# A change to a kernel

A Trainium2 kernel in Tile for eight cores. Each change is traced through the code before it is run; then its result is given, and at the end why.

## The inputs

From the reference program:

~~~python
kernel_name = 'mk_seq_postln_d1_jaxref_r4_78abd4'
~~~

The reference program's inputs, by name, type and shape, before any split over the cores:

~~~text
L0_attn_x: bfloat16 [8, 1024, 256]
L0_attn_c_attn_w: bfloat16 [768, 256]
L0_attn_c_attn_b: bfloat16 [768]
L0_attn_q2l_w: bfloat16 [32, 16]
L0_attn_q2l_b: bfloat16 [32]
L0_attn_kv2l_w: bfloat16 [32, 16]
L0_attn_kv2l_b: bfloat16 [32]
L0_attn_l2o_w: bfloat16 [16, 32]
L0_attn_l2o_b: bfloat16 [16]
L0_attn_wqk_w: bfloat16 [32, 32]
L0_attn_wqk_b: bfloat16 [32]
L0_attn_cproj_w: bfloat16 [256, 256]
L0_attn_cproj_b: bfloat16 [256]
L0_ffn_gate_w: bfloat16 [256, 8]
L0_ffn_w1: bfloat16 [8, 256, 512]
L0_ffn_b1: bfloat16 [8, 512]
L0_ffn_ln1_g: bfloat16 [8, 512]
L0_ffn_ln1_b: bfloat16 [8, 512]
L0_ffn_w2: bfloat16 [8, 512, 256]
L0_ffn_b2: bfloat16 [8, 256]
L0_ffn_ln_g: bfloat16 [256]
L0_ffn_ln_b: bfloat16 [256]
~~~

## The kernel

This version passes the check below. Lines that stand in the diff are not repeated here, as marked.

~~~python
import ml_dtypes
import numpy as np
# ... lines 3 to 9 stand in the diff
ALU = mybir.AluOpType
ACTF = mybir.ActivationFunctionType
AX = mybir.AxisListType
T, C, H, HD, L = 1024, 256, 16, 16, 32
NT = 8
E, DH = 8, 512
SCALE = L ** -0.5
# ... lines 17 to 24 stand in the diff
    ident = np.eye(128, dtype=np.float32)
    m16 = (p[:, None] // 16 == np.arange(8)[None, :]).astype(np.float32)
    m32 = (p[:, None] // 32 == np.arange(4)[None, :]).astype(np.float32)
    R = np.zeros((32, 32), np.float32)
    for i in range(16):
        R[2 * i, 2 * i + 1] = -1.0
        R[2 * i + 1, 2 * i] = 1.0
    Rbd = np.kron(np.eye(4, dtype=np.float32), R)
    rep4 = np.zeros((128, 128), np.float32)
    rep4[:32] = np.tile(np.eye(32, dtype=np.float32), (1, 4))
    sel = np.zeros((128, 8, 128), np.float32)
    for e in range(8):
# ... lines 37 to 43 stand in the diff
    sin = np.repeat(np.sin(fr), 2, -1).T
    cs = np.stack([np.tile(cos, (4, 1)), np.tile(sin, (4, 1))], 1).astype(bf)
    return small, cs
def kernel(tc, ins, outs):
    nc = tc.nc
    out = outs[0]
    V, S, PE, G, SY = nc.vector, nc.scalar, nc.tensor, nc.gpsimd, nc.sync
    g = lambda n: (lambda t: t[tuple(slice(None) for _ in t.shape)])(ins["L0_" + n])
    small_np, cs_np = _tables()
# ... lines 53 to 64 stand in the diff
        def mps(shape, dt=F32, name="m"):
            return ps_m.tile(shape, dt, name=name, tag="m")
        xt = cst.tile([128, NT, C], BF, name="xt")
        xsrc = g("attn_x")[0].rearrange("(t p) c -> p t c", p=128)
        tab = cst.tile([128, NS], BF, name="tab")
        cw = cst.tile([128, 6, C], BF, name="cw")
        SY.dma_start(out=tab[:], in_=small_d[:, :])
        SY.dma_start(out=cw[:], in_=g("attn_c_attn_w").rearrange("(c p) k -> p c k", p=128))
        SY.dma_start(out=xt[:, 0:2, :], in_=xsrc[:, 0:2, :])
        q2l = cst.tile([32, 16], BF, name="q2l")
        kv2l = cst.tile([32, 16], BF, name="kv2l")
        l2o = cst.tile([16, 32], BF, name="l2o")
        wqk = cst.tile([32, 32], BF, name="wqk")
        S.dma_start(out=q2l[:], in_=g("attn_q2l_w")[:, :])
        S.dma_start(out=kv2l[:], in_=g("attn_kv2l_w")[:, :])
        S.dma_start(out=l2o[:], in_=g("attn_l2o_w")[:, :])
        S.dma_start(out=wqk[:], in_=g("attn_wqk_w")[:, :])
        cs = cst.tile([128, 2, T], BF, name="cs")
        S.dma_start(out=cs[:], in_=cs_d[:, :, :])
        cb = cst.tile([128, 6], BF, name="cb")
        colb = cst.tile([32, 4], BF, name="colb")
        with nc.allow_non_contiguous_dma(reason="small bias columns"):
            G.dma_start(out=cb[:], in_=g("attn_c_attn_b").rearrange("(c p) -> p c", p=128))
            for k, n in enumerate(["attn_q2l_b", "attn_kv2l_b", "attn_wqk_b"]):
                G.dma_start(out=colb[:, k:k + 1], in_=g(n).unsqueeze(1))
            G.dma_start(out=colb[0:16, 3:4], in_=g("attn_l2o_b").unsqueeze(1))
        SY.dma_start(out=xt[:, 2:8, :], in_=xsrc[:, 2:8, :])
        cpw = cst.tile([128, 2, C], BF, name="cpw")
        SY.dma_start(out=cpw[:], in_=g("attn_cproj_w").rearrange("(c p) k -> p c k", p=128))
        rows = cst.tile([128, C], BF, name="rows")
        V.memset(rows[:], 0.0)
# ... lines 96 to 120 stand in the diff
        m32 = tab[:, o:o + 4]; o += 4
# ... lines 122 to 130 stand in the diff
                            in1=mask.unsqueeze(2).to_broadcast([128, n, w]), op=ALU.mult)
            return t
        def rep_transpose(src, rows_, width, reps, name):
            r = wk.tile([rows_, reps, width], BF, name="rp" + name, tag="rp")
            V.tensor_copy(out=r[:], in_=src.unsqueeze(1).to_broadcast([rows_, reps, width]))
            p = mps([reps * width, rows_], BF, name="rt" + name)
            PE.transpose(p[:], r[:].rearrange("p a b -> p (a b)"), ident[0:rows_, 0:rows_])
            return p, r
        pq, _ = rep_transpose(q2l[:], 32, 16, 8, "q")
        bdq = blockdiag(pq[:], 8, 32, m16, "bdq")
        pk, kvrep = rep_transpose(kv2l[:], 32, 16, 8, "k")
        bdk = blockdiag(pk[:], 8, 32, m16, "bdk")
        pr = mps([32, 16])
        PE.matmul(pr[:], lhsT=RT[0:32, :], rhs=kv2l[:], start=True, stop=True)
        kv2lR = cst.tile([32, 16], BF, name="kv2lR")
        V.tensor_copy(out=kv2lR[:], in_=pr[:])
        pkr, _ = rep_transpose(kv2lR[:], 32, 16, 8, "kr")
        bdkR = blockdiag(pkr[:], 8, 32, m16, "bdkR")
        pw, _ = rep_transpose(wqk[:], 32, 32, 4, "w")
        wbd = blockdiag(pw[:], 4, 32, m32, "wbd")
        wbd2 = wbd[:].rearrange("p a b -> p (a b)")
        pwr = mps([128, 128])
        PE.matmul(pwr[:], lhsT=Rbd, rhs=wbd2, start=True, stop=True)
        wbdR = cst.tile([128, 128], BF, name="wbdR")
        V.tensor_copy(out=wbdR[:], in_=pwr[:])
        pl = mps([32, 16], BF)
        PE.transpose(pl[:], l2o[:], ident[0:16, 0:16])
        l2oT = cst.tile([32, 16], BF, name="l2oT")
        V.tensor_copy(out=l2oT[:], in_=pl[:])
        l2oTr = cst.tile([32, 8, 16], BF, name="l2oTr")
        V.tensor_copy(out=l2oTr[:], in_=l2oT[:].unsqueeze(1).to_broadcast([32, 8, 16]))
        kvrep2 = cst.tile([32, 8, 16], BF, name="kvrep2")
        V.tensor_copy(out=kvrep2[:], in_=kv2l[:].unsqueeze(1).to_broadcast([32, 8, 16]))
        pM = mps([128, 16])
        PE.matmul(pM[:], lhsT=kvrep2[:].rearrange("p a b -> p (a b)"), rhs=l2oT[:], start=True, stop=True)
        bdM = blockdiag(pM[:], 8, 16, m16, "bdM")
        bdM2 = bdM[:].rearrange("p a b -> p (a b)")
        bias = cst.tile([128, 3, 4], F32, name="bias")
        for which, bd, rc0, colk in ((0, bdq, 0, 0), (1, bdk, 2, 1), (2, bdkR, 2, 1)):
            pb = mps([128, 4])
            bd2 = bd[:].rearrange("p a b -> p (a b)")
            if which == 2:
                prb = mps([32, 1])
                PE.matmul(prb[:], lhsT=RT[0:32, :], rhs=colb[:, 1:2], start=True, stop=True)
                rb = cst.tile([32, 1], BF, name="rb")
                V.tensor_copy(out=rb[:], in_=prb[:])
                bcol = rb[:]
            else:
                bcol = colb[:, colk:colk + 1]
            for grp in range(4):
                PE.matmul(pb[:, grp:grp + 1], lhsT=bd2[:, (grp % 2) * 128:(grp % 2) * 128 + 128],
                          rhs=cb[:, rc0 + grp // 2:rc0 + grp // 2 + 1], start=True, stop=False, skip_group_check=True)
                PE.matmul(pb[:, grp:grp + 1], lhsT=rep4[0:32, :], rhs=bcol, start=False, stop=True, skip_group_check=True)
            V.tensor_copy(out=bias[:, which, :], in_=pb[:])
        bwq = cst.tile([128, 1], F32, name="bwq")
        pbw = mps([128, 1])
        PE.matmul(pbw[:], lhsT=rep4[0:32, :], rhs=colb[:, 2:3], start=True, stop=True)
        V.tensor_copy(out=bwq[:], in_=pbw[:])
        rep16 = cst.tile([16, 8, 16], BF, name="rep16")
        V.tensor_copy(out=rep16[:], in_=ident[0:16, 0:16].unsqueeze(1).to_broadcast([16, 8, 16]))
        pcy = mps([128, 2])
        for rc in range(2):
            PE.matmul(pcy[:, rc:rc + 1], lhsT=bdM2, rhs=cb[:, 4 + rc:5 + rc], start=True, stop=False, skip_group_check=True)
            PE.matmul(pcy[:, rc:rc + 1], lhsT=l2oTr[:].rearrange("p a b -> p (a b)"), rhs=colb[:, 1:2], start=False, stop=False, skip_group_check=True)
            PE.matmul(pcy[:, rc:rc + 1], lhsT=rep16[:].rearrange("p a b -> p (a b)"), rhs=colb[0:16, 3:4], start=False, stop=True, skip_group_check=True)
        cy = cst.tile([128, 2], F32, name="cy")
        V.tensor_copy(out=cy[:], in_=pcy[:])
        cyb = cst.tile([128, 2, 128], BF, name="cyb")
        V.tensor_copy(out=cyb[:], in_=cy[:].unsqueeze(2).to_broadcast([128, 2, 128]))
        cpT = cst.tile([128, 2, C], BF, name="cpT")
        for ic in range(2):
            pt = mps([128, C], BF)
            for oc in range(2):
                PE.transpose(pt[:, oc * 128:oc * 128 + 128], cpw[:, oc, ic * 128:ic * 128 + 128], ident)
            V.tensor_copy(out=cpT[:, ic, :], in_=pt[:])
# ... lines 206 to 212 stand in the diff
        for nm, bd, rc0 in (("q", bdq, 0), ("k", bdk, 2), ("r", bdkR, 2)):
            A[nm] = cst.tile([128, 2, 512], BF, name="A" + nm)
            for ic in range(2):
                pa = ps_s.tile([128, 512], F32, name="pa", tag="s")
                for rc in range(2):
                    PE.matmul(pa[:, rc * 256:rc * 256 + 256], lhsT=cw[:, rc0 + rc, ic * 128:ic * 128 + 128],
                              rhs=bd[:].rearrange("p a b -> p (a b)"), start=True, stop=True, skip_group_check=True)
                S.copy(out=A[nm][:, ic, :], in_=pa[:])
        Mv = cst.tile([128, 2, 256], BF, name="Mv")
        for ic in range(2):
            pa = ps_s.tile([128, 256], F32, name="pa", tag="s")
            for rc in range(2):
# ... lines 225 to 231 stand in the diff
        G.memset(qz[:].rearrange("p a b c d -> p (a b c d)"), 0.0)
        V.memset(va[:, :, :, 16:17], 1.0)
        def project(t0, n):
            N = n * 128
            ts = slice(t0 * 128, t0 * 128 + N)
            for ic in range(2):
                p = mps([128, N], BF)
                for k in range(n):
                    PE.transpose(p[:, k * 128:k * 128 + 128], xt[:, t0 + k, ic * 128:ic * 128 + 128], ident)
                V.tensor_copy(out=xT[:, ic, ts], in_=p[:])
            for grp in range(4):
                gs = slice(grp * 128, grp * 128 + 128)
                prods = {}
                for nm in ("q", "k", "r"):
                    p = mps([128, N])
                    for ic in range(2):
                        PE.matmul(p[:], lhsT=A[nm][:, ic, gs], rhs=xT[:, ic, ts], start=(ic == 0), stop=(ic == 1))
                    prods[nm] = p
                    if nm == "q":
                        qc = wk.tile([128, N], BF, name="qc", tag="qc")
                        qs = wk.tile([128, N], BF, name="qs", tag="qs")
                        V.scalar_tensor_tensor(out=qc[:], in0=p[:], scalar=bias[:, 0, grp:grp + 1], in1=cs[:, 0, ts], op0=ALU.add, op1=ALU.mult)
                        V.scalar_tensor_tensor(out=qs[:], in0=p[:], scalar=bias[:, 0, grp:grp + 1], in1=cs[:, 1, ts], op0=ALU.add, op1=ALU.mult)
                    else:
                        ci = 0 if nm == "k" else 1
                        kc = wk.tile([128, N], BF, name="kc" + nm, tag="kc" + nm)
                        V.scalar_tensor_tensor(out=kc[:], in0=p[:], scalar=bias[:, 1 + ci, grp:grp + 1], in1=cs[:, ci, ts], op0=ALU.add, op1=ALU.mult)
                        prods[nm] = kc
                G.tensor_tensor(out=kT[:, grp, ts], in0=prods["k"][:], in1=prods["r"][:], op=ALU.add)
                pf = mps([128, N])
                PE.matmul(pf[:], lhsT=wbd2, rhs=qc[:], start=True, stop=False)
                PE.matmul(pf[:], lhsT=wbdR[:], rhs=qs[:], start=False, stop=True)
                qf = wk.tile([128, N], BF, name="qf", tag="qf")
                V.tensor_scalar(out=qf[:], in0=pf[:], scalar1=bwq[:, 0:1], scalar2=None, op0=ALU.add)
                for r in range(4):
                    eng = V if r < 2 else G
                    eng.tensor_copy(out=qz[32 * r:32 * r + 32, grp, t0:t0 + n, r, :],
                                    in_=qf[32 * r:32 * r + 32, :].rearrange("p (a b) -> p a b", a=n))
            for k in range(n):
                p = mps([128, 256])
                for ic in range(2):
# ... lines 273 to 295 stand in the diff
            for j in range(i + 1):
                for u in range(2):
                    ps = ps_s.tile([128, 2, 512], F32, name="ps", tag="s")
                    for c in range(2):
                        grp = 2 * u + c
                        PE.matmul(ps[:, c, :], lhsT=kT[:, grp, j * 128:j * 128 + 128],
                                  rhs=qz[:, grp, i].rearrange("p a b -> p (a b)"), start=True, stop=True)
                    P = pp.tile([128, 8, 128], BF, name="P", tag="P")
                    S.activation(out=P[:], in_=ps[:].rearrange("p c (a b) -> p (c a) b", a=4), func=ACTF.Exp, scale=SCALE, bias=shiftc[:, 0:1])
                    if j == i:
                        G.affine_select(out=P[:], in_=P[:], pattern=[[0, 8], [1, 128]], compare_op=ALU.is_ge,
                                        fill=0.0, base=0, channel_multiplier=-1)
                    for k in range(8):
                        h = 8 * u + k
                        PE.matmul(O[:, h * VW:h * VW + VW], lhsT=P[:, k, :], rhs=va[:, j, h, :],
# ... lines 311 to 319 stand in the diff
            y = wk.tile([128, H, HD], BF, name="y", tag="y")
            V.tensor_tensor(out=y[:], in0=O3[:, :, 0:16], in1=rl[:].unsqueeze(2).to_broadcast([128, H, HD]), op=ALU.mult)
            y2 = y[:].rearrange("p h d -> p (h d)")
            pt = mps([128, 2, 128], BF)
            for fc in range(2):
                PE.transpose(pt[:, fc, :], y2[:, fc * 128:fc * 128 + 128], ident)
            yT = wk.tile([128, 2, 128], BF, name="yT", tag="yT")
            V.tensor_copy(out=yT[:], in_=pt[:])
            pz = mps([128, C])
            for fc in range(2):
                PE.matmul(pz[:], lhsT=yT[:, fc, :], rhs=cpT[:, fc, :], start=(fc == 0), stop=(fc == 1))
            xc = wk.tile([128, C], F32, name="xc", tag="xc")
            G.tensor_tensor(out=xc[:], in0=xt[:, i, :], in1=crow[:], op=ALU.add)
            r = wk.tile([128, C], F32, name="r", tag="r")
# ... lines 334 to 357 stand in the diff
            V.max_index(out=i8[:], in_max=m8[:], in_values=lg[:])
            fi = wk.tile([128, 2], F32, name="fi", tag="fi")
            V.tensor_copy(out=fi[:], in_=i8[:, 0:2])
# ... lines 361 to 429 stand in the diff
            cc.wait_inc(recv, 16, acquire=[every[:]])
        for r in range(8):
            SY.dma_start(out=out[r].rearrange("(t p) c -> p t c", p=128), in_=every[:, r, :].rearrange("p (t c) -> p t c", t=NT))
~~~

## The check

Each version is built for the chip and then run in the instruction-level simulator with its race detector on. The run must end, and the outputs must be finite and agree with the reference within bounds. A version can fail by a data race, a semaphore race, a deadlock, NaN or inf, wrong values, a read of memory that it has not written, or a refusal by the build. The simulator fills memory that was never written with NaN and refuses most reads of bytes that still belong to an earlier tile. Tile gives a tile its slot at its first write; tiles of one tag take their slots in the order in which the code first writes them, while other ready work may be reordered; a deadlock over slots is found when the kernel is built.

## Change 1, to the kernel above

~~~diff
--- before.py
+++ after.py
@@ -3,7 +3,6 @@
 import concourse.bass as bass
 import concourse.tile as tile
 from concourse import mybir
-from concourse.kernels.custom_comms.mesh import tile_mesh_allgather_device
 BF = mybir.dt.bfloat16
 F32 = mybir.dt.float32
 U32 = mybir.dt.uint32
@@ -17,8 +16,15 @@
 SHIFT = 20.0
 EPS = 1e-5
 VW = 17
+CHUNKS = ((0, 1, 2, 3, 4, 5, 6, 7),)
+R8 = ("core_a", "core_b", "hbm")
 def input_shard_spec():
-    return {"L0_attn_x": (("core_a", "core_b", "hbm"), None, None)}
+    return {
+        "L0_attn_x": (R8, None, None),
+        "L0_ffn_w1": (R8, None, None),
+        "L0_ffn_b1": (R8, None),
+        "L0_ffn_ln1_g": (R8, None),
+    }
 def _tables():
     bf = ml_dtypes.bfloat16
     p = np.arange(128)
@@ -37,7 +43,13 @@
         sel[e, e, :] = 1.0
     RT = np.zeros((128, 32), np.float32)
     RT[:32] = R.T
-    small = np.concatenate([ident, m16, m32, Rbd, rep4, RT, sel.reshape(128, -1)], 1).astype(bf)
+    tri = (p[:, None] < p[None, :]).astype(np.float32)
+    on = np.ones((128, 128), np.float32)
+    neg0 = np.zeros((128, 128), np.float32)
+    neg0[0] = -1.0 / 256
+    sel1 = np.zeros((128, 128), np.float32)
+    sel1[1] = 1.0
+    small = np.concatenate([ident, m16, m32, Rbd, rep4, RT, sel[:, 0], tri, on, on / 256, neg0, sel1], 1).astype(bf)
     inv = 1.0 / 10000.0 ** (np.arange(0, L, 2, dtype=np.float32) / L)
     fr = np.outer(np.arange(T, dtype=np.float32), inv)
     cos = np.repeat(np.cos(fr), 2, -1).T
@@ -53,12 +65,11 @@
     small_d = nc.inline_tensor(small_np, "smalltab")
     cs_d = nc.inline_tensor(cs_np, "cstab")
     NS = small_np.shape[1]
-    cp = tc.alloc_tile_pool(name="cp", bufs=1) if False else None
     from contextlib import ExitStack
     with ExitStack() as st:
         cst = st.enter_context(tc.sbuf_pool(name="cst", bufs=1))
         wk = st.enter_context(tc.sbuf_pool(name="wk", bufs=2))
-        pp = st.enter_context(tc.sbuf_pool(name="pp", bufs=4))
+        pp = st.enter_context(tc.sbuf_pool(name="pp", bufs=3))
         ps_s = st.enter_context(tc.psum_pool(name="ps_s", bufs=2))
         ps_o = st.enter_context(tc.psum_pool(name="ps_o", bufs=2))
         ps_m = st.enter_context(tc.psum_pool(name="ps_m", bufs=2))
@@ -96,25 +107,23 @@
         G.dma_start(out=rows[0:1, :], in_=g("attn_cproj_b").unsqueeze(0))
         gw = cst.tile([128, 2, E], BF, name="gw")
         G.dma_start(out=gw[:], in_=g("ffn_gate_w").rearrange("(c p) e -> p c e", p=128))
-        w1 = cst.tile([128, E, 2, DH], BF, name="w1")
+        w1 = cst.tile([128, 2, DH], BF, name="w1")
+        g1 = cst.tile([128, DH], BF, name="g1")
+        b1 = cst.tile([1, DH], BF, name="b1")
         w2 = cst.tile([128, E, 4, C], BF, name="w2")
-        b1 = cst.tile([128, DH], BF, name="b1")
-        b2 = cst.tile([128, C], BF, name="b2")
-        V.memset(b1[:], 0.0)
-        V.memset(b2[:], 0.0)
-        G.dma_start(out=b1[0:8, :], in_=g("ffn_b1")[:, :])
-        G.dma_start(out=b2[0:8, :], in_=g("ffn_b2")[:, :])
-        g1 = cst.tile([128, E, DH], BF, name="g1")
         be1 = cst.tile([128, E, DH], BF, name="be1")
         gf = cst.tile([128, C], BF, name="gf")
         bfi = cst.tile([128, C], BF, name="bfi")
-        G.dma_start(out=g1[:], in_=g("ffn_ln1_g").flatten().partition_broadcast(128).rearrange("p (e h) -> p e h", e=E))
-        G.dma_start(out=be1[:], in_=g("ffn_ln1_b").flatten().partition_broadcast(128).rearrange("p (e h) -> p e h", e=E))
-        G.dma_start(out=gf[:], in_=g("ffn_ln_g").partition_broadcast(128))
-        G.dma_start(out=bfi[:], in_=g("ffn_ln_b").partition_broadcast(128))
+        SY.dma_start(out=w1[:], in_=g("ffn_w1")[0].rearrange("(c p) h -> p c h", p=128))
+        SY.dma_start(out=g1[:], in_=g("ffn_ln1_g")[0].partition_broadcast(128))
+        SY.dma_start(out=b1[:], in_=g("ffn_b1"))
+        V.memset(be1[:], 0.0)
         for e in range(E):
-            SY.dma_start(out=w1[:, e], in_=g("ffn_w1")[e].rearrange("(c p) h -> p c h", p=128))
             SY.dma_start(out=w2[:, e], in_=g("ffn_w2")[e].rearrange("(c p) d -> p c d", p=128))
+        SY.dma_start(out=be1[1:2, :, 0:C], in_=g("ffn_b2").unsqueeze(0))
+        SY.dma_start(out=be1[0:1], in_=g("ffn_ln1_b").unsqueeze(0))
+        SY.dma_start(out=gf[:], in_=g("ffn_ln_g").partition_broadcast(128))
+        SY.dma_start(out=bfi[:], in_=g("ffn_ln_b").partition_broadcast(128))
         o = 0
         ident = tab[:, 0:128]; o = 128
         m16 = tab[:, o:o + 8]; o += 8
@@ -122,9 +131,67 @@
         Rbd = tab[:, o:o + 128]; o += 128
         rep4 = tab[:, o:o + 128]; o += 128
         RT = tab[:, o:o + 32]; o += 32
-        sel = tab[:, o:o + 1024].rearrange("p (e k) -> p e k", e=8)
+        sel0 = tab[:, o:o + 128]; o += 128
+        tri = tab[:, o:o + 128]; o += 128
+        ones = tab[:, o:o + 128]; o += 128
+        ones256 = tab[:, o:o + 128]; o += 128
+        neg0 = tab[:, o:o + 128]; o += 128
+        sel1 = tab[:, o:o + 128]; o += 128
         neghalf = cst.tile([128, 1], F32, name="neghalf")
         V.memset(neghalf[:], -0.5)
+        xsd, yd = [], []
+        for c, ch in enumerate(CHUNKS):
+            xsd.append(tc.dram_tile([8 * 128 * len(ch), C], BF, name="xsd%d" % c))
+            yd.append(tc.dram_tile([(2 * len(ch) + 7) * 128, C], BF, name="yd%d" % c))
+        zero = cst.tile([128, 512], BF, name="zero")
+        V.memset(zero[:], 0.0)
+        for d in xsd:
+            n = d.shape[0] * C // (128 * 512)
+            SY.dma_start(out=d[:].flatten().rearrange("(n p f) -> p n f", p=128, f=512), in_=zero[:].unsqueeze(1).to_broadcast([128, n, 512]))
+        def prep_expert():
+            wmine = cst.tile([128, 1408], BF, name="wmine")
+            wc = cst.tile([128, 2, DH], BF, name="wc")
+            b1p = cst.tile([128, DH], BF, name="b1p")
+            V.memset(b1p[:], 0.0)
+            for k in range(3):
+                src = b1[:] if k == 2 else w1[:, k, :]
+                n = 1 if k == 2 else 128
+                dst = b1p[0:1, :] if k == 2 else wc[:, k, :]
+                sm = wk.tile([128, 1], F32, name="sm", tag="sm")
+                V.tensor_reduce(out=sm[0:n], in_=src, op=ALU.add, axis=AX.X)
+                mn = wk.tile([128, 1], F32, name="mn", tag="mn")
+                V.tensor_scalar(out=mn[0:n], in0=sm[0:n], scalar1=1.0 / DH, scalar2=None, op0=ALU.mult)
+                V.tensor_scalar(out=dst, in0=src, scalar1=mn[0:n, 0:1], scalar2=None, op0=ALU.subtract)
+            pr_ = mps([128, DH])
+            PE.matmul(pr_[:], lhsT=ones256, rhs=wc[:, 0, :], start=True, stop=False)
+            PE.matmul(pr_[:], lhsT=ones256, rhs=wc[:, 1, :], start=False, stop=False)
+            PE.matmul(pr_[:], lhsT=neg0, rhs=b1p[:], start=False, stop=True)
+            wp = cst.tile([128, 2, DH], BF, name="wp")
+            for k in range(2):
+                V.scalar_tensor_tensor(out=wp[:, k, :], in0=pr_[:], scalar=-1.0, in1=wc[:, k, :], op0=ALU.mult, op1=ALU.add)
+                G.tensor_tensor(out=wmine[:, k * DH:k * DH + DH], in0=wp[:, k, :], in1=g1[:], op=ALU.mult)
+            pT = mps([128, 4, C], BF)
+            for hc in range(4):
+                for k in range(2):
+                    PE.transpose(pT[:, hc, k * 128:k * 128 + 128], wp[:, k, hc * 128:hc * 128 + 128], ident)
+            wpT = cst.tile([128, 4, C], BF, name="wpT", tag="wc")
+            V.tensor_copy(out=wpT[:], in_=pT[:])
+            pG = mps([128, 3, 128])
+            for hc in range(4):
+                PE.matmul(pG[:, 0:2, :].rearrange("p a b -> p (a b)"), lhsT=wpT[:, hc, 0:128], rhs=wpT[:, hc, :],
+                          start=(hc == 0), stop=(hc == 3), skip_group_check=True)
+            for hc in range(4):
+                PE.matmul(pG[:, 2, :], lhsT=wpT[:, hc, 128:256], rhs=wpT[:, hc, 128:256],
+                          start=False, stop=(hc == 3), skip_group_check=True)
+            V.tensor_scalar(out=wmine[:, 1024:1152], in0=pG[:, 0, :], scalar1=1.0 / DH, scalar2=None, op0=ALU.mult)
+            V.tensor_scalar(out=wmine[:, 1152:1280], in0=pG[:, 1, :], scalar1=2.0 / DH, scalar2=None, op0=ALU.mult)
+            V.tensor_scalar(out=wmine[:, 1280:1408], in0=pG[:, 2, :], scalar1=1.0 / DH, scalar2=None, op0=ALU.mult)
+            wall = cst.tile([128, 8, 1408], BF, name="wall")
+            with tc.collective(replica_groups=[list(range(8))], shared_outs=[wall[:]], sems=1) as cc:
+                (recv,) = cc.sems
+                cc.remote_dma_broadcast_einops(wall[:], wmine[:], remote_sem=recv, repeat="R p f -> S p R f")
+                cc.wait_inc(recv, 16, acquire=[wall[:]])
+            return wall
         def blockdiag(src_rep, n, w, mask, name):
             t = cst.tile([128, n, w], BF, name=name)
             V.tensor_tensor(out=t[:], in0=src_rep.unsqueeze(1).to_broadcast([128, n, w]),
@@ -206,7 +273,7 @@
         pcr = mps([128, C])
         PE.matmul(pcr[:], lhsT=cyb[:, 0, :], rhs=cpT[:, 0, :], start=True, stop=False)
         PE.matmul(pcr[:], lhsT=cyb[:, 1, :], rhs=cpT[:, 1, :], start=False, stop=False)
-        PE.matmul(pcr[:], lhsT=sel[:, 0, :], rhs=rows[:], start=False, stop=True)
+        PE.matmul(pcr[:], lhsT=sel0, rhs=rows[:], start=False, stop=True)
         crow = cst.tile([128, C], F32, name="crow")
         V.tensor_copy(out=crow[:], in_=pcr[:])
         A = {}
@@ -225,7 +292,7 @@
                 PE.matmul(pa[:, rc * 128:rc * 128 + 128], lhsT=cw[:, 4 + rc, ic * 128:ic * 128 + 128], rhs=bdM2,
                           start=True, stop=True, skip_group_check=True)
             S.copy(out=Mv[:, ic, :], in_=pa[:])
-        xT = cst.tile([128, 2, T], BF, name="xT")
+        xT = cst.tile([128, 2, T], BF, name="xT", tag="xTm")
         kT = cst.tile([128, 4, T], BF, name="kT")
         qz = cst.tile([128, 4, NT, 4, 128], BF, name="qz", tag="big")
         va = cst.tile([128, NT, H, VW], BF, name="va")
@@ -273,23 +340,42 @@
                     PE.matmul(p[:], lhsT=xT[:, ic, (t0 + k) * 128:(t0 + k + 1) * 128], rhs=Mv[:, ic, :], start=(ic == 0), stop=(ic == 1))
                 V.tensor_copy(out=va[:, t0 + k, :, 0:16], in_=p[:].rearrange("p (h d) -> p h d", h=H))
         x1 = cst.tile([128, NT, C], F32, name="x1")
-        x1T = cst.tile([128, 2, T], BF, name="x1T")
-        cmb = cst.tile([128, NT, 128], BF, name="cmb")
-        cmbf = cst.tile([128, NT, E], F32, name="cmbf")
-        V.memset(cmb[:], 0.0)
+        x1b = cst.tile([128, NT, C], F32, name="x1b")
+        shiftc = cst.tile([128, 1], F32, name="shiftc")
+        V.memset(shiftc[:], -SHIFT)
+        ebase = cst.tile([128, 1], F32, name="ebase")
+        V.memset(ebase[:], float(np.e))
         iota8 = cst.tile([128, 8], F32, name="iota8")
-        for k in range(8):
-            V.memset(iota8[:, k:k + 1], float(k))
+        G.iota(iota8[:], pattern=[[1, 8]], base=0, channel_multiplier=0, allow_small_or_imprecise_dtypes=True)
+        iotam = cst.tile([128, 24], F32, name="iotam")
+        G.iota(iotam[:], pattern=[[1, 24]], base=0, channel_multiplier=0, allow_small_or_imprecise_dtypes=True)
+        thr = cst.tile([128, 8], F32, name="thr")
+        G.iota(thr[:], pattern=[[128, 8]], base=0, channel_multiplier=0, allow_small_or_imprecise_dtypes=True)
+        lem = cst.tile([128, 8, 8], F32, name="lem")
+        V.tensor_tensor(out=lem[:], in0=iota8[:].unsqueeze(1).to_broadcast([128, 8, 8]),
+                        in1=iota8[:].unsqueeze(2).to_broadcast([128, 8, 8]), op=ALU.is_le)
+        wgt = cst.tile([128, NT, 2], F32, name="wgt")
+        ohs = cst.tile([128, NT, 2, 8], F32, name="ohs")
+        psel = cst.tile([128, NT, 2], F32, name="psel")
+        runs = cst.tile([128, len(CHUNKS), 8], BF, name="runs")
+        V.memset(runs[:], 0.0)
+        pgs = mps([128, E])
+        for fc in range(2):
+            PE.matmul(pgs[:], lhsT=ones, rhs=gw[:, fc, :], start=(fc == 0), stop=(fc == 1))
+        gsum = cst.tile([128, E], F32, name="gsum")
+        V.tensor_copy(out=gsum[:], in_=pgs[:])
+        def rstd(var, n, name):
+            ve = wk.tile([128, n], F32, name="ve" + name, tag="ve" + name)
+            G.tensor_scalar(out=ve[:], in0=var, scalar1=EPS, scalar2=None, op0=ALU.add)
+            rs = wk.tile([128, n], F32, name="rs" + name, tag="rs" + name)
+            G.tensor_tensor(out=rs[:], in0=ve[:], in1=neghalf[:].to_broadcast([128, n]), op=ALU.pow)
+            return rs
         def layernorm_stats(src, name):
             stt = wk.tile([128, 6], F32, name="st" + name, tag="st")
             mv = wk.tile([128, 2], F32, name="mv" + name, tag="mv")
             V.bn_stats(out=stt[:], in_=src)
             V.bn_aggr(out=mv[:], in_=stt[:])
-            ve = wk.tile([128, 1], F32, name="ve" + name, tag="ve")
-            G.tensor_scalar(out=ve[:], in0=mv[:, 1:2], scalar1=EPS, scalar2=None, op0=ALU.add)
-            rs = wk.tile([128, 1], F32, name="rs" + name, tag="rs")
-            G.tensor_tensor(out=rs[:], in0=ve[:], in1=neghalf[:], op=ALU.pow)
-            return mv, rs
+            return mv, rstd(mv[:, 1:2], 1, name)
         def attention(i):
             O = ps_o.tile([128, H * VW], F32, name="O", tag="o")
             first = True
@@ -311,9 +397,9 @@
                                   start=first, stop=(j == i), skip_group_check=True)
                         first = False
             return O
-        shiftc = cst.tile([128, 1], F32, name="shiftc")
-        V.memset(shiftc[:], -SHIFT)
-        def post(i, O):
+        def post(i, O, wall):
+            ci = [c for c, ch in enumerate(CHUNKS) if i in ch][0]
+            cap = 128 * len(CHUNKS[ci])
             O3 = O[:].rearrange("p (h d) -> p h d", h=H)
             rl = wk.tile([128, H], F32, name="rl", tag="rl")
             V.reciprocal(out=rl[:], in_=O3[:, :, 16])
@@ -334,24 +420,23 @@
             V.tensor_tensor(out=r[:], in0=pz[:], in1=xc[:], op=ALU.add)
             mv, rs = layernorm_stats(r[:], "a")
             V.tensor_scalar(out=x1[:, i, :], in0=r[:], scalar1=mv[:, 0:1], scalar2=rs[:, 0:1], op0=ALU.subtract, op1=ALU.mult)
-            xb = wk.tile([128, C], BF, name="xb", tag="xb")
-            V.tensor_copy(out=xb[:], in_=x1[:, i, :])
+            G.tensor_tensor(out=x1b[:, i, :], in0=x1[:, i, :], in1=bfi[:], op=ALU.add)
+            xh = wk.tile([128, C], BF, name="xh", tag="xh")
+            V.tensor_scalar(out=xh[:], in0=x1[:, i, :], scalar1=1.0, scalar2=None, op0=ALU.add)
             xlo = wk.tile([128, C], BF, name="xlo", tag="xlo")
-            V.tensor_tensor(out=xlo[:], in0=x1[:, i, :], in1=xb[:], op=ALU.subtract)
+            V.scalar_tensor_tensor(out=xlo[:], in0=x1[:, i, :], scalar=1.0, in1=xh[:], op0=ALU.add, op1=ALU.subtract)
             pt2 = mps([128, 2, 2, 128], BF)
             for fc in range(2):
-                PE.transpose(pt2[:, 0, fc, :], xb[:, fc * 128:fc * 128 + 128], ident)
+                PE.transpose(pt2[:, 0, fc, :], xh[:, fc * 128:fc * 128 + 128], ident)
                 PE.transpose(pt2[:, 1, fc, :], xlo[:, fc * 128:fc * 128 + 128], ident)
-            V.tensor_copy(out=x1T[:, :, i * 128:i * 128 + 128], in_=pt2[:, 0])
-            xlT = wk.tile([128, 2, 128], BF, name="xlT", tag="xlT")
-            V.tensor_copy(out=xlT[:], in_=pt2[:, 1])
+            xhT = wk.tile([128, 2, 2, 128], BF, name="xhT", tag="xhT")
+            V.tensor_copy(out=xhT[:], in_=pt2[:])
             pg = mps([128, E])
-            for fc in range(2):
-                PE.matmul(pg[:], lhsT=x1T[:, fc, i * 128:i * 128 + 128], rhs=gw[:, fc, :], start=(fc == 0), stop=False)
-            for fc in range(2):
-                PE.matmul(pg[:], lhsT=xlT[:, fc, :], rhs=gw[:, fc, :], start=False, stop=(fc == 1))
+            for lo in range(2):
+                for fc in range(2):
+                    PE.matmul(pg[:], lhsT=xhT[:, lo, fc, :], rhs=gw[:, fc, :], start=(lo + fc == 0), stop=(lo + fc == 2))
             lg = wk.tile([128, E], F32, name="lg", tag="lg")
-            V.tensor_copy(out=lg[:], in_=pg[:])
+            V.tensor_tensor(out=lg[:], in0=pg[:], in1=gsum[:], op=ALU.subtract)
             m8 = wk.tile([128, 8], F32, name="m8", tag="m8")
             i8 = wk.tile([128, 8], U32, name="i8", tag="i8")
             V.max(out=m8[:], in_=lg[:])
@@ -361,69 +446,151 @@
             nd = wk.tile([128, 1], F32, name="nd", tag="nd")
             V.tensor_tensor(out=nd[:], in0=m8[:, 1:2], in1=m8[:, 0:1], op=ALU.subtract)
             ex = wk.tile([128, 1], F32, name="ex", tag="ex")
-            S.activation(out=ex[:], in_=nd[:], func=ACTF.Exp)
-            w = wk.tile([128, 2], F32, name="w", tag="w")
+            G.tensor_tensor(out=ex[:], in0=ebase[:], in1=nd[:], op=ALU.pow)
             dn = wk.tile([128, 1], F32, name="dn", tag="dn")
             V.tensor_scalar(out=dn[:], in0=ex[:], scalar1=1.0, scalar2=None, op0=ALU.add)
-            V.reciprocal(out=w[:, 0:1], in_=dn[:])
-            V.tensor_tensor(out=w[:, 1:2], in0=ex[:], in1=w[:, 0:1], op=ALU.mult)
-            oh = wk.tile([128, E], F32, name="oh", tag="oh")
-            V.tensor_scalar(out=oh[:], in0=iota8[:], scalar1=fi[:, 0:1], scalar2=w[:, 0:1], op0=ALU.is_equal, op1=ALU.mult)
-            oh2 = wk.tile([128, E], F32, name="oh2", tag="oh2")
-            V.tensor_scalar(out=oh2[:], in0=iota8[:], scalar1=fi[:, 1:2], scalar2=w[:, 1:2], op0=ALU.is_equal, op1=ALU.mult)
-            V.tensor_tensor(out=cmbf[:, i, :], in0=oh[:], in1=oh2[:], op=ALU.add)
-            V.tensor_copy(out=cmb[:, i, 0:8], in_=cmbf[:, i, :])
+            V.reciprocal(out=wgt[:, i, 0:1], in_=dn[:])
+            V.tensor_tensor(out=wgt[:, i, 1:2], in0=ex[:], in1=wgt[:, i, 0:1], op=ALU.mult)
+            for k in range(2):
+                V.tensor_scalar(out=ohs[:, i, k, :], in0=iota8[:], scalar1=fi[:, k:k + 1], scalar2=None, op0=ALU.is_equal)
+            oh = wk.tile([128, E], BF, name="oh", tag="oh")
+            V.tensor_tensor(out=oh[:], in0=ohs[:, i, 0, :], in1=ohs[:, i, 1, :], op=ALU.add)
+            pv = mps([128, 16], name="pv")
+            PE.matmul(pv[:, 8:16], lhsT=tri, rhs=oh[:], start=True, stop=False, skip_group_check=True)
+            PE.matmul(pv[:, 8:16], lhsT=ones, rhs=runs[:, ci, :], start=False, stop=False, skip_group_check=True)
+            V.tensor_tensor(out=runs[:, ci, :], in0=runs[:, ci, :], in1=oh[:], op=ALU.add)
+            for ep in range(4):
+                pu = mps([128, 2, 2, 128], name="pu")
+                for k in range(2):
+                    gm = wall[:, 2 * ep + k, 1024:1408].rearrange("p (a b) -> p a b", a=3)
+                    PE.matmul(pu[:, k, 0, :], lhsT=gm[:, 0, :], rhs=xhT[:, 0, 0, :], start=(k == 0), stop=True, skip_group_check=True)
+                    PE.matmul(pu[:, k, 1, :], lhsT=gm[:, 1, :], rhs=xhT[:, 0, 0, :], start=False, stop=False, skip_group_check=True)
+                    PE.matmul(pu[:, k, 1, :], lhsT=gm[:, 2, :], rhs=xhT[:, 0, 1, :], start=False, stop=True, skip_group_check=True)
+                prod = wk.tile([128, 2, 2, 128], BF, name="prod", tag="prod")
+                V.tensor_tensor(out=prod[:], in0=pu[:], in1=xhT[:, 0].unsqueeze(1).to_broadcast([128, 2, 2, 128]), op=ALU.mult)
+                for k in range(2):
+                    for fc in range(2):
+                        PE.matmul(pv[:, 2 * ep + k:2 * ep + k + 1], lhsT=prod[:, k, fc, :], rhs=ones[:, 0:1],
+                                  start=False, stop=True, skip_group_check=True)
+            pvs = wk.tile([128, 16], F32, name="pvs", tag="pvs")
+            V.tensor_copy(out=pvs[:], in_=pv[:])
+            sel = wk.tile([128, 2, 2, 8], F32, name="sel", tag="sel")
+            V.tensor_tensor(out=sel[:], in0=pvs[:].rearrange("p (a b) -> p a b", a=2).unsqueeze(1).to_broadcast([128, 2, 2, 8]),
+                            in1=ohs[:, i].unsqueeze(2).to_broadcast([128, 2, 2, 8]), op=ALU.mult)
+            vs = wk.tile([128, 2, 2], F32, name="vs", tag="vs")
+            V.tensor_reduce(out=vs[:], in_=sel[:], op=ALU.add, axis=AX.X)
+            V.tensor_copy(out=psel[:, i, :], in_=vs[:, :, 1])
+            slot = wk.tile([128, 2], U32, name="slot", tag="slot")
+            V.scalar_tensor_tensor(out=slot[:], in0=fi[:], scalar=float(cap), in1=vs[:, :, 1], op0=ALU.mult, op1=ALU.add)
+            rse = rstd(vs[:, :, 0], 2, "e")
+            for k in range(2):
+                xs = wk.tile([128, C], BF, name="xs", tag="xs%d" % k)
+                V.tensor_scalar(out=xs[:], in0=xh[:], scalar1=rse[:, k:k + 1], scalar2=None, op0=ALU.mult)
+                G.indirect_dma_start(out=xsd[ci][:], out_offset=bass.IndirectOffsetOnAxis(ap=slot[:, k:k + 1], axis=0),
+                                     in_=xs[:], in_offset=None)
+        def route(ci):
+            ch = CHUNKS[ci]
+            n = len(ch)
+            cap, nm = 128 * n, 2 * n + 7
+            pcn = mps([128, 8], name="pcn")
+            PE.matmul(pcn[:], lhsT=ones, rhs=runs[:, ci, :], start=True, stop=True)
+            cnt = wk.tile([128, 8], F32, name="cnt", tag="cnt")
+            V.tensor_copy(out=cnt[:], in_=pcn[:])
+            gt = wk.tile([128, 8, n], F32, name="gt", tag="gt")
+            V.tensor_tensor(out=gt[:], in0=cnt[:].unsqueeze(2).to_broadcast([128, 8, n]),
+                            in1=thr[:, 0:n].unsqueeze(1).to_broadcast([128, 8, n]), op=ALU.is_gt)
+            nte = wk.tile([128, 8], F32, name="nte", tag="nte")
+            V.tensor_reduce(out=nte[:], in_=gt[:], op=ALU.add, axis=AX.X)
+            cm = wk.tile([128, 8, 8], F32, name="cm", tag="cm")
+            V.tensor_tensor(out=cm[:], in0=nte[:].unsqueeze(1).to_broadcast([128, 8, 8]), in1=lem[:], op=ALU.mult)
+            end = wk.tile([128, 8], F32, name="end", tag="end")
+            V.tensor_reduce(out=end[:], in_=cm[:], op=ALU.add, axis=AX.X)
+            past = wk.tile([128, 2, nm, 7], F32, name="past", tag="past")
+            V.tensor_tensor(out=past[:, 0], in0=iotam[:, 0:nm].unsqueeze(2).to_broadcast([128, nm, 7]),
+                            in1=end[:, 0:7].unsqueeze(1).to_broadcast([128, nm, 7]), op=ALU.is_ge)
+            gap = wk.tile([128, 8], F32, name="gap", tag="gap")
+            V.tensor_scalar(out=gap[:], in0=nte[:], scalar1=-128.0, scalar2=float(cap), op0=ALU.mult, op1=ALU.add)
+            V.tensor_tensor(out=past[:, 1], in0=past[:, 0], in1=gap[:, 0:7].unsqueeze(1).to_broadcast([128, nm, 7]), op=ALU.mult)
+            er = wk.tile([128, 2, nm], F32, name="er", tag="er")
+            V.tensor_reduce(out=er[:], in_=past[:], op=ALU.add, axis=AX.X)
+            V.scalar_tensor_tensor(out=er[:, 1, :], in0=iotam[:, 0:nm], scalar=128.0, in1=er[:, 1, :], op0=ALU.mult, op1=ALU.add)
+            eri = cst.tile([128, 2, nm], mybir.dt.int32, name="eri%d" % ci)
+            V.tensor_scalar(out=eri[:], in0=er[:], scalar1=float(8 * cap - 128), scalar2=None, op0=ALU.min)
+            start = wk.tile([128, 8], F32, name="start", tag="start")
+            V.tensor_tensor(out=start[:], in0=end[:], in1=nte[:], op=ALU.subtract)
+            sx = wk.tile([128, 2 * n, 8], F32, name="sx", tag="sx")
+            i0 = ch[0]
+            V.tensor_tensor(out=sx[:], in0=ohs[:, i0:i0 + n].rearrange("p a b c -> p (a b) c"),
+                            in1=start[:].unsqueeze(1).to_broadcast([128, 2 * n, 8]), op=ALU.mult)
+            so = wk.tile([128, 2 * n], F32, name="so", tag="so")
+            V.tensor_reduce(out=so[:], in_=sx[:], op=ALU.add, axis=AX.X)
+            gi = cst.tile([128, n, 2], U32, name="gi%d" % ci)
+            V.scalar_tensor_tensor(out=gi[:].rearrange("p a b -> p (a b)"), in0=so[:], scalar=128.0,
+                                   in1=psel[:, i0:i0 + n, :].rearrange("p a b -> p (a b)"), op0=ALU.mult, op1=ALU.add)
+            return eri, gi
+        def experts(ci, eri, wall):
+            ch = CHUNKS[ci]
+            n = len(ch)
+            cap, nm = 128 * n, 2 * n + 7
+            for m in range(nm):
+                row = SY.value_load(eri[0:1, 1, m:m + 1], min_val=0, max_val=8 * cap - 128)
+                ex = PE.value_load(eri[0:1, 0, m:m + 1], min_val=0, max_val=7)
+                xg = wk.tile([128, C], BF, name="xg", tag="xg", bufs=4)
+                SY.dma_start(out=xg[:], in_=xsd[ci][bass.ds(row, 128), :])
+                pt = mps([128, 2, 128], BF)
+                for fc in range(2):
+                    PE.transpose(pt[:, fc, :], xg[:, fc * 128:fc * 128 + 128], ident)
+                xgT = wk.tile([128, 2, 128], BF, name="xgT", tag="xgT", bufs=3)
+                V.tensor_copy(out=xgT[:], in_=pt[:])
+                ph = ps_s.tile([128, 4, 128], F32, name="ph", tag="s")
+                for hc in range(4):
+                    hs = slice(hc * 128, hc * 128 + 128)
+                    for fc in range(2):
+                        PE.matmul(ph[:, hc, :], lhsT=wall[:, bass.ds(ex, 1), fc * DH + hc * 128:fc * DH + hc * 128 + 128].rearrange("p a b -> p (a b)"),
+                                  rhs=xgT[:, fc, :], start=(hc + fc == 0), stop=False, skip_group_check=True)
+                    PE.matmul(ph[:, hc, :], lhsT=be1[:, bass.ds(ex, 1), hs].rearrange("p a b -> p (a b)"), rhs=sel0, start=False, stop=True, skip_group_check=True)
+                a = wk.tile([128, 4, 128], BF, name="a", tag="a", bufs=3)
+                S.activation(out=a[:], in_=ph[:], func=ACTF.Gelu)
+                py = ps_o.tile([128, C], F32, name="py", tag="o")
+                for hc in range(4):
+                    PE.matmul(py[:], lhsT=a[:, hc, :], rhs=w2[:, bass.ds(ex, 1), hc, :].rearrange("p a b -> p (a b)"), start=(hc == 0), stop=False)
+                PE.matmul(py[:], lhsT=sel1, rhs=be1[:, bass.ds(ex, 1), 0:C].rearrange("p a b -> p (a b)"), start=False, stop=True)
+                yo = wk.tile([128, C], BF, name="yo", tag="yo", bufs=3)
+                V.tensor_copy(out=yo[:], in_=py[:])
+                SY.dma_start(out=yd[ci][m * 128:m * 128 + 128, :], in_=yo[:])
+        mine = cst.tile([128, NT, C], BF, name="mine", tag="xTm")
+        every = cst.tile([128, 8, NT * C], BF, name="every", tag="big")
+        def combine(ci, gi):
+            for q, t in enumerate(CHUNKS[ci]):
+                ys = []
+                for k in range(2):
+                    yk = wk.tile([128, C], BF, name="yk", tag="yk%d" % k)
+                    G.indirect_dma_start(out=yk[:], out_offset=None, in_=yd[ci][:],
+                                         in_offset=bass.IndirectOffsetOnAxis(ap=gi[:, q, k:k + 1], axis=0))
+                    ys.append(yk)
+                acc = wk.tile([128, C], F32, name="acc", tag="acc")
+                V.scalar_tensor_tensor(out=acc[:], in0=ys[0][:], scalar=wgt[:, t, 0:1], in1=x1[:, t, :], op0=ALU.mult, op1=ALU.add)
+                V.scalar_tensor_tensor(out=acc[:], in0=ys[1][:], scalar=wgt[:, t, 1:2], in1=acc[:], op0=ALU.mult, op1=ALU.add)
+                mv, rs = layernorm_stats(acc[:], "f")
+                n1 = wk.tile([128, C], F32, name="n1", tag="n1")
+                V.scalar_tensor_tensor(out=n1[:], in0=acc[:], scalar=mv[:, 0:1], in1=gf[:], op0=ALU.subtract, op1=ALU.mult)
+                V.scalar_tensor_tensor(out=n1[:], in0=n1[:], scalar=rs[:, 0:1], in1=x1b[:, t, :], op0=ALU.mult, op1=ALU.add)
+                mv, rs = layernorm_stats(n1[:], "g")
+                V.tensor_scalar(out=mine[:, t, :], in0=n1[:], scalar1=mv[:, 0:1], scalar2=rs[:, 0:1], op0=ALU.subtract, op1=ALU.mult)
         project(0, 2)
+        wall = prep_expert()
         for i in range(0, 2):
-            post(i, attention(i))
+            post(i, attention(i), wall)
         project(2, 2)
         for i in range(2, 4):
-            post(i, attention(i))
+            post(i, attention(i), wall)
         project(4, 4)
         for i in range(4, 8):
-            post(i, attention(i))
-        mine = cst.tile([128, NT, C], BF, name="mine")
-        every = cst.tile([128, 8, NT * C], BF, name="every", tag="big")
-        acc = cst.tile([128, NT, C], F32, name="acc")
-        for t in range(NT):
-            tsl = slice(t * 128, t * 128 + 128)
-            pc = mps([128, 128], BF)
-            PE.transpose(pc[:], cmb[:, t, :], ident)
-            cT = wk.tile([128, 128], BF, name="cT", tag="cT")
-            V.tensor_copy(out=cT[:], in_=pc[:])
-            pa = mps([128, C])
-            PE.matmul(pa[:], lhsT=cT[:], rhs=b2[:], start=True, stop=True)
-            V.tensor_tensor(out=acc[:, t, :], in0=pa[:], in1=x1[:, t, :], op=ALU.add)
-            for e in range(E):
-                ph = ps_s.tile([128, DH], F32, name="ph", tag="s")
-                for ic in range(2):
-                    PE.matmul(ph[:], lhsT=x1T[:, ic, tsl], rhs=w1[:, e, ic, :], start=(ic == 0), stop=False)
-                PE.matmul(ph[:], lhsT=sel[:, e, :], rhs=b1[:], start=False, stop=True)
-                mv, rs = layernorm_stats(ph[:], "h")
-                z = wk.tile([128, DH], BF, name="z", tag="z")
-                V.tensor_scalar(out=z[:], in0=ph[:], scalar1=mv[:, 0:1], scalar2=rs[:, 0:1], op0=ALU.subtract, op1=ALU.mult)
-                V.tensor_tensor(out=z[:], in0=z[:], in1=g1[:, e, :], op=ALU.mult)
-                G.tensor_tensor(out=z[:], in0=z[:], in1=be1[:, e, :], op=ALU.add)
-                a = wk.tile([128, DH], BF, name="a", tag="a")
-                S.activation(out=a[:], in_=z[:], func=ACTF.Gelu)
-                pt = mps([128, 4, 128], BF)
-                for k in range(4):
-                    PE.transpose(pt[:, k, :], a[:, k * 128:k * 128 + 128], ident)
-                aT = wk.tile([128, 4, 128], BF, name="aT", tag="aT")
-                V.tensor_copy(out=aT[:], in_=pt[:])
-                py = ps_o.tile([128, C], F32, name="py", tag="o")
-                for k in range(4):
-                    PE.matmul(py[:], lhsT=aT[:, k, :], rhs=w2[:, e, k, :], start=(k == 0), stop=(k == 3))
-                V.scalar_tensor_tensor(out=acc[:, t, :], in0=py[:], scalar=cmbf[:, t, e:e + 1], in1=acc[:, t, :], op0=ALU.mult, op1=ALU.add)
-            mv, rs = layernorm_stats(acc[:, t, :], "f")
-            n1 = wk.tile([128, C], F32, name="n1", tag="n1")
-            V.tensor_scalar(out=n1[:], in0=acc[:, t, :], scalar1=mv[:, 0:1], scalar2=rs[:, 0:1], op0=ALU.subtract, op1=ALU.mult)
-            V.tensor_tensor(out=n1[:], in0=n1[:], in1=gf[:], op=ALU.mult)
-            V.tensor_tensor(out=n1[:], in0=n1[:], in1=bfi[:], op=ALU.add)
-            V.tensor_tensor(out=n1[:], in0=n1[:], in1=x1[:, t, :], op=ALU.add)
-            mv, rs = layernorm_stats(n1[:], "g")
-            V.tensor_scalar(out=mine[:, t, :], in0=n1[:], scalar1=mv[:, 0:1], scalar2=rs[:, 0:1], op0=ALU.subtract, op1=ALU.mult)
-        tile_mesh_allgather_device(tc, every[:], mine[:].rearrange("p t c -> p (t c)"), repeat="R p f -> S p R f", replica_groups=[list(range(8))]) if False else None
+            post(i, attention(i), wall)
+        for ci in range(len(CHUNKS)):
+            eri, gi = route(ci)
+            experts(ci, eri, wall)
+            combine(ci, gi)
         with tc.collective(replica_groups=[list(range(8))], shared_outs=[every[:]], sems=1) as cc:
             (recv,) = cc.sems
             cc.remote_dma_broadcast_einops(every[:], mine[:].rearrange("p t c -> p (t c)"), remote_sem=recv, repeat="R p f -> S p R f")
~~~

### Trace

1. Hunks in order.
   - The allgather import goes. `CHUNKS` is one chunk of eight tiles. The shard spec gains `ffn_w1`, `ffn_b1` and `ffn_ln1_g`.
   - The table gains tri, ones, ones/256, neg0 and sel1, and keeps only `sel[:, 0]`.
   - `pp` goes from 4 to 3 buffers.
   - `w1`, `g1`, `b1` shrink to one expert. `be1` becomes a zeroed tile with ln1_b in row 0 and b2 in row 1.
   - DRAM tiles `xsd`, `yd` and a zero fill are added. `prep_expert` adds a collective into `wall`.
   - `xT` takes tag "xTm", later shared by `mine`.
   - `post` gains routing, a variance and a scatter. `route`, `experts` and `combine` replace the dense expert loop.

2. Table. Widths are 128+8+4+128+128+32, then six blocks of 128. The slices take sel0, tri, ones, ones256, neg0, sel1 in the concatenation's order. The entries 1/256 and -1/256 are exact in bf16. Names and columns match.

3. Loads. `g("ffn_w1")[0]` is [256,512] on each core, and `b1` is [1,512] from a [1,512] shard. `be1` is memset on all 128 partitions before its two row DMAs; the overlap on rows 0 and 1 is a dependency that Tile tracks. No partition of `be1` reaches the PE unwritten.

4. Is the folded weight right? `wc` is w1 minus its row mean. `pr_` is colsum(wc)/256 - b1c/256, because neg0 row 0 is -1/256 and `b1p` is zero off row 0. So `wp` = wc - colsum/256 + b1c/256. The token operand is `xh` = x1+1. `x1` is normalized without affine, so its sum is 0 and the sum of `xh` is 256 up to rounding. Then xh@wp = x1@wc + colsum - colsum + b1c, which is the centered h. The algebra holds.

5. Variance. `pG[:, 0:2]` gives G00 and G01, and `pG[:, 2]` gives G11, scaled by 1/512, 2/512 and 1/512. In `post`, block 1 as lhsT has K in half 0 and M in half 1, so `pu[:, k, 1]` = 2·G01ᵀx0 + G11·x1. It is multiplied by half 1 of `xhT` and summed by `ones[:, 0:1]`. The result is the full quadratic form, hence E[h²] with mean zero.

6. PSUM flags. In `pG`, the start at hc=0 clears the whole bank's bits; block 2 then begins with start=False on clear bits and overwrites, as the Trainium skill's PSUM page states for groups on disjoint columns. In `pu` only k=0 block 0 starts; the other three blocks overwrite, and block 1 of each k then adds. Nothing clears a live partial.
   - In `pv`, tri starts on columns 8:16, and columns 0:8 first arrive with start=False. Could a variance matmul precede that start? Its `prod` needs a `pu`, and `pu` shares tag "m", first written in code order after `pv`. So the clear comes first.
   - `ph` starts only at hc+fc==0, and later hc columns overwrite. Each hc slice gets two weight products plus be1.

7. Slots of tag "m", two buffers. `pv` holds one across four `pu`. `pu` 0 takes the other and frees it after `prod`; `pu` 1 takes that free one, and so on to `pu` 3. A strict rotation would lock, but slots come from a free pool. `pvs` frees `pv` at the end. `prep_expert` holds `pr_`, `pT`, `pG` in turn, each read by V before it is released. No cycle follows from the printed lines.

8. Banks. `ps` is 2 banks × 2, "o" 2 and "m" 2, so 8. `pr_` and `pu` are 2048 bytes; `pT` is 4·256·2 = 2048; `pG` 1536; `ph` 2048. Each matmul output stays in one bank.

9. Shared tags. `wpT` takes tag "wc"; both are 2048 bytes. The last readers of `wc` are the `pr_` matmuls and the `wp` operation, all earlier in code. `mine` follows `xT`, whose last read is in `project(4, 4)`, and both are 4096 bytes. `every` follows `qz` at 32768 bytes, a sharing whose line the change leaves in form. Releases precede the new first writes.

10. Routing by hand. Tile 0: `runs` is zero (memset), so the position is the count of earlier tokens through tri. Tile 7 adds ones@runs over seven tiles. Per-partition counts stay at 8 or less, exact in bf16. slot = fi·1024 + pos, at most 8191; `xsd` has 8·128·8 = 8192 rows. `sel` broadcasts a=0 (variance) and a=1 (position) against `ohs`, so `vs[:, :, 0]` and `vs[:, :, 1]` are named correctly.

11. `route`. `gt` gives ceil(cnt/128), and `lem` makes `end` inclusive. For tile m, row = 128m + Σ over passed experts of (1024 - 128·nte) = e·1024 + 128(m - start). 2048 assignments need at most 16+7 = 23 tiles, and nm = 23. Surplus m lands on expert 7, capped at row 8064 by the min; 8064+128 = 8192, inside. `yd` has 2944 rows and all 23 blocks are stored. gi = 128·start + pos stays inside the blocks of real tiles.

12. Is unwritten DRAM read? Rows with no token hold the zero fill: 32·128·512 elements equals 8192·256. Scatters name the whole `xsd` as output, so the zero DMA, the scatters and the dynamic reads `xsd[ci][bass.ds(row, 128), :]` overlap and get waits. The gathers name the whole `yd`, after every store. Slots are unique within a DMA, since positions are unique per expert and each column holds one choice per token.

13. Experts. `wall[:, ex, fc*512+hc*128 ...]` is [K,128 hidden], giving `ph` as hidden × token; sel0 adds row 0 of `be1`. Gelu gives `a` already transposed for `w2[:, ex, hc, :]`; sel1 adds row 1, that is b2. The rstd is already in `xs`, a per-token scale that commutes with the matmul. Gain was folded into `wmine`.

14. Operands. G's compute touches only SBUF, as in `x1b`, `ex` by pow, iota, `wmine`. Each V instruction has at most one PSUM tensor input. Reductions write F32. `ebase` pow nd is e^(l1-l0), at most 1. DVE patterns have at most three free dims. Register loads `PE.value_load` and `SY.value_load` read `eri` in SBUF with bounds 0..7 and 0..8064; the Trainium skill does not say more about such loads.

15. Collectives. `wall` has its own slot and its own `recv`; waiting for 16 follows the form of the final exchange, which uses a separate `cc`. The 3-D `wall` and 2-D `wmine` match the einops string as `every` and `mine` do. Expert order r follows the same axes as the output order.

16. Space. Removed is about 14 KB of `w1`, 7 of `g1`, 8 of `acc`, 4 of `x1T`, 4 of `mine`, 2 of `cmb` and 2 of `pp`. Added is 22 KB of `wall`, 8 of `x1b`, about 9 of prep tiles and some small work tiles. Growth is small.

17. Accuracy. Logits use `xh` plus `xlo` minus an F32 `gsum`, so routing keeps about the former precision. Expert values are bf16 as before, with one extra rounding in `xs` and `yo`. No loss that clearly exceeds a bound appears.

18. Weighing. No certain fault was found. The riskiest new access is the dynamic read of `xsd`, closed by the zero fill and the min at `8 * cap - 128`. Residual risk lies in the register-indexed operands, the second collective and the unseen tolerance. The forecast is that the version passes.

Verdict before the run: it passes the check (chance of passing: 70 in 100).

### Result

The version passed the check.

## Why change 1 passed

A near version produced NaN or inf:

~~~text
concourse.bass_interp.WorkerFailure: Worker process crashed during simulation: 1 (exit code 1), 2 (exit code 1), 3 (exit code 1), 4 (exit code 1), 5 (exit code 1), 6 (exit code 1), 7 (exit code 1), 8 (exit code 1)
Worker 1 raised bass_rust.NonfiniteError: xsd0_347 has 7936 nan elements, 24.21875%
(The other workers' errors are in this exception's `raised`, and on stderr.)
~~~

From that version to this one:

~~~diff
--- before.py
+++ after.py
@@ -140,4 +140,13 @@
         neghalf = cst.tile([128, 1], F32, name="neghalf")
         V.memset(neghalf[:], -0.5)
+        xsd, yd = [], []
+        for c, ch in enumerate(CHUNKS):
+            xsd.append(tc.dram_tile([8 * 128 * len(ch), C], BF, name="xsd%d" % c))
+            yd.append(tc.dram_tile([(2 * len(ch) + 7) * 128, C], BF, name="yd%d" % c))
+        zero = cst.tile([128, 512], BF, name="zero")
+        V.memset(zero[:], 0.0)
+        for d in xsd:
+            n = d.shape[0] * C // (128 * 512)
+            SY.dma_start(out=d[:].flatten().rearrange("(n p f) -> p n f", p=128, f=512), in_=zero[:].unsqueeze(1).to_broadcast([128, n, 512]))
         def prep_expert():
             wmine = cst.tile([128, 1408], BF, name="wmine")
@@ -480,8 +489,4 @@
                 G.indirect_dma_start(out=xsd[ci][:], out_offset=bass.IndirectOffsetOnAxis(ap=slot[:, k:k + 1], axis=0),
                                      in_=xs[:], in_offset=None)
-        xsd, yd = [], []
-        for c, ch in enumerate(CHUNKS):
-            xsd.append(tc.dram_tile([8 * 128 * len(ch), C], BF, name="xsd%d" % c))
-            yd.append(tc.dram_tile([(2 * len(ch) + 7) * 128, C], BF, name="yd%d" % c))
         def route(ci):
             ch = CHUNKS[ci]
~~~

The riskiest read is `SY.dma_start(out=xg[:], in_=xsd[ci][bass.ds(row, 128), :])`. It always fetches 128 rows, but the scatters write only the rows of `slot`, one per token and choice. An expert's last tile is rarely full, and tiles beyond the used ones normally hold no tokens, so some fetched rows have no scatter. The line that keeps them written is `SY.dma_start(out=d[:].flatten()...`, run for each `d in xsd` from the memset `zero`. Its n is 8192·256/(128·512) = 32, so it covers all 8192 rows.

The near version allocates `xsd` after the definition of `post` and has no fill. Its message names `xsd0_347` with 7936 NaN elements, 24.21875%. That makes 32768 elements, or 128 rows of 256, of which 31 rows were unwritten: likely one partly filled tile of the row fetch. The rule comes from the check: memory never written holds NaN.

The early fill must also land before the scatters, or it would erase tokens. The Trainium skill's DMA page orders two DMAs only by a completion wait, and Tile generates that wait from the overlap on `xsd`. Filler outputs in `yd` stay unused, because `gi` points only at token rows. What a chip's stale DRAM bytes would do was not run.

The trace in hindsight. The forecast was right. Step 12 decided it: it asked whether unwritten DRAM is read and closed that with the zero fill, recounted as 32·128·512 = 8192·256. The pass settles the open doubts of steps 7, 14, 15 and 17 for the check: slots of tag "m", register loads, the second collective and the tolerance. Step 12 took the waits on `xsd` from whole-tile dependencies, and step 7 the free pool, both from the builder's described behaviour rather than a printed line. Steps 9 and 15 leaned partly on the form of the older exchange and the `qz` sharing.

To carry over. When a dense loop becomes scatter into padded per-expert blocks followed by fixed-size block reads, check that some earlier write covers every row a block can fetch, including the partial last block and surplus blocks, and that the scatters wait for it.
